# A change to a kernel

A Trainium2 kernel in raw Bass. Each change is traced through the code before it is run; then its result is given, and at the end why.

## The inputs

The reference program's inputs, by name, type and shape:

~~~text
x: float32 [4, 512, 512]
fside_BxSxS_0: float32 [4, 512, 512]
cond_512: float32 [4, 128]
L0_cond_w: float32 [512]
L0_cond_u: float32 [512]
L0_ffn_router_weight: float32 [64, 512]
L0_ffn_router_bias: float32 [64]
L0_ffn_expert_bias: float32 [64, 512]
L1_cond_w: float32 [512]
L1_cond_u: float32 [512]
L1_ffn_lut: float32 [16]
L1_ffn_gate_idx: int32 [1376, 512]
L1_ffn_up_idx: int32 [1376, 512]
L1_ffn_down_idx: int32 [512, 1376]
~~~

## The kernel

This version passes the check below. Parts that the changes do not touch are left out, as marked.

~~~python
from contextlib import ExitStack
import concourse.bass as bass
from concourse import mybir
F32 = mybir.dt.float32
F32R = mybir.dt.float32r
I32 = mybir.dt.int32
I16 = mybir.dt.int16
U8 = mybir.dt.uint8
ALU = mybir.AluOpType
ACT = mybir.ActivationFunctionType
P = 128
B, T, C = 4, 512, 512
CC = C // P
E = 64
# ... lines 15 to 27 left out
def build(nc, x, k, cond, w, u, router_w, router_b, expert_b, lut, idx, y):
    ctx = ExitStack()
    with ctx:
        def sb(name, shape, dt=F32, into=ctx):
            return into.enter_context(nc.sbuf_tensor(name, shape, dt))
        def ps(name):
            return ctx.enter_context(nc.psum_tensor(name, [P, T], F32))
        def sem(name):
            return ctx.enter_context(nc.semaphore(name))
        x1_dram = nc.dram_tensor("x1_scratch", (B, CC, P, T), F32, kind="Internal").ap()
        xh = sb("xh", [P, CC, T], F32R)
        xl = sb("xl", [P, CC, T], F32R)
        base1 = sb("base1", [P, CC, T])
        act_h = [sb(f"act_h{p}", [P, T]) for p in range(2)]
        hh = [sb(f"hh{p}", [P, T], F32R) for p in range(2)]
        hl = [sb(f"hl{p}", [P, T], F32R) for p in range(2)]
        rw = sb("rw", [P, CC, E])
        rb = sb("rb", [P, E])
        eb = sb("eb", [E, C])
        ones = sb("ones", [P, P])
        ident = sb("ident", [P, P])
        cond_t = sb("cond_t", [P, B])
        w_in = sb("w_in", [P, 2 * CC])
        u_in = sb("u_in", [P, 2 * CC])
        tf = sb("tf", [P, 4, B])
        dec0 = sb("dec0", [P, 2, 2 * CC])
        dec = sb("dec", [P, B, 2 * CC])
        osc = sb("osc", [P, B])
# ... lines 56 to 61 stand in the diff
        lut_in = sb("lut_in", [P, 16])
        lut_d = sb("lut_d", [P, 8])
        ps_g, ps_u, ps_a, ps_b = ps("ps_g"), ps("ps_u"), ps("ps_a"), ps("ps_b")
        ps_d = [ps(f"ps_d{c}") for c in range(CC)]
        consts_in = sem("consts_in")
        late_consts_in = sem("late_consts_in")
        pool_consts = sem("pool_consts")
        cond_sum = sem("cond_sum")
        setup_exp = sem("setup_exp")
        setup_dve = sem("setup_dve")
# ... lines 72 to 74 left out
        held = {n: sem(f"held_{n}") for n in ("act", "dve", "pool", "pe", "sp")}
        idx_in = [sem("idx_in0"), sem("idx_in1")]
        idx_narrow = sem("idx_narrow")
        bits03_ready = sem("bits03_ready")
        bits12_ready = sem("bits12_ready")
        leaves_act = sem("leaves_act")
        leaves_pool = sem("leaves_pool")
        pairs_done = sem("pairs_done")
        fours_done = sem("fours_done")
        weight_full = sem("weight_full")
# ... lines 85 to 91 stand in the diff
            silu_done h_full h_hi h_lo down_done bank_done down_used""".split()
        S = {n: sem(n) for n in names}
        nums = sorted(s.num for s in S.values())
        assert nums == list(range(nums[0], nums[0] + len(nums)))
        cleared = range(nums[0], nums[-1] + 1)
        def hold(eng, name, s, value):
            eng.wait_ge(s, value)
            eng.sem_inc(held[name], 1)
        def begin_round(eng, name, n):
            if not isinstance(n, int) or n > 0:
                hold(eng, name, go, n)
# ... lines 103 to 114 left out
        v["wh"] = sb("wh", [P, FJ, WJ], F32R)
        v["wl"] = sb("wl", [P, FJ, WJ], F32R)
        block_lookup(nc, v)
        block_rounds(nc, v, [("loop", 2, B - 2), (B, B - 1, None)])
def row(a, b, c):
    return a.rearrange("b c p t -> (b c p) t")[bass.ds((b * CC + c) * P, P), :]
class Products:
    def __init__(self, nc, v):
        self.nc, self.S = nc, v["S"]
        self.v = v
    def exact(self, out, terms):
        ops = [(a, m) for (ah, al, mh, ml) in terms for (a, m) in ((ah, mh), (al, mh), (ah, ml))]
        for n, (a, m) in enumerate(ops):
            ins = self.nc.tensor.matmul(out, a, m, start=n == 0, stop=n == len(ops) - 1)
        return ins
# ... lines 130 to 141 left out
    def down(self, pe, j):
        wh, wl, hh, hl, ps_d = (self.v[n] for n in ("wh", "wl", "hh", "hl", "ps_d"))
        pe.wait_ge(self.S["h_lo"], j + 1)
        K = P if j < FJ - 1 else FLAST
        for c in range(CC):
            s = slice((2 * CC + c) * P, (2 * CC + c + 1) * P)
            for n, (a, m) in enumerate(((wh, hh), (wl, hh), (wh, hl))):
                ins = self.nc.tensor.matmul(ps_d[c][:, :], a[0:K, j, s], m[j % 2][0:K, :],
                                            start=(j == 0 and n == 0), stop=(j == FJ - 1 and n == 2))
            if j == FJ - 1:
                ins.then_inc(self.S["bank_done"], 1)
        if j < FJ - 1:
            ins.then_inc(self.S["down_done"], 1)
# ... lines 155 to 160 left out
    def hidden(self, wait, j, q):
# ... lines 162 to 164 left out
        self.nc.vector.tensor_tensor(h, h, self.v["ps_u"][:, :], ALU.mult).then_inc(self.S["h_full"], 1)
# ... lines 166 to 175 left out
    def fetch_x1(self, sp, b, x1b):
        for c in range(CC):
            sp.dma_start(x1b[c][:, :], row(self.v["x1_dram"], b, c)).then_inc(self.S["x1_back"], 16)
    def store_y(self, sp, b, x1b):
        for c in range(CC):
            sp.wait_ge(self.S["down_used"], c + 1)
            sp.dma_start(row(self.v["y"], b, c), x1b[c][:, :]).then_inc(self.v["y_out"], 16)
    def add_x1(self, dve, x1b):
        dve.wait_ge(self.S["x1_back"], 16 * CC)
        for c in range(CC):
            dve.wait_ge(self.S["bank_done"], c + 1)
            self.nc.vector.tensor_tensor(x1b[c][:, :], x1b[c][:, :], self.v["ps_d"][c][:, :],
                                         ALU.add).then_inc(self.S["down_used"], 1)
# ... lines 189 to 196 left out
    def input_lo(self, eng, of, chunks):
        for c in chunks:
            eng.wait_ge(self.S["x_hi"], c + 1)
            of.tensor_tensor(self.v["xl"][:, c, :], self.v["base1"][:, c, :], self.v["xh"][:, c, :].bitcast(F32),
                             ALU.subtract).then_inc(self.S["x_lo"], 1)
def block_first(nc, v):
    sb, S, begin_round, end_round, next_round = (v[n] for n in "sb S begin_round end_round next_round".split())
# ... lines 204 to 222 left out
    with ExitStack() as tmp:
        def t(name, shape, dt=F32):
            return sb(f"{name}_first", shape, dt, tmp)
        kb = [[t(f"kb{r}{c}", [P, T]) for c in range(CC)] for r in range(R2)]
# ... lines 227 to 242 left out
        def _(sp):
            def load(a, dst, sems, r, c):
                sp.dma_start(dst[r][c][:, :], row(a, r, c)).then_inc(sems[r][c], 16)
            load(k, kb, k_first, 0, 0)
            load_constants(nc, v, sp, late=False)
            load(x, xb, x_first, 0, 0)
            for c in range(1, CC):
                load(k, kb, k_first, 0, c)
                load(x, xb, x_first, 0, c)
            load_constants(nc, v, sp, late=True)
            for c in range(CC):
                load(k, kb, k_first, 1, c)
# ... lines 255 to 257 left out
            for n in range(R2 * CC):
                r, c = divmod(n, CC)
                sp.wait_ge(S["x1_ready"], n + 1)
                sp.dma_start(row(x1_dram, r, c), x1s[c][:, :]).then_inc(v["x1_first"][c], 16)
# ... lines 262 to 265 left out
        def _(act):
            def ek_of(r, c):
                act.wait_ge(S["k_capped"], r * CC + c + 1)
                nc.scalar.activation(ek[c][:, :], ek[c][:, :], ACT.Exp).then_inc(S["ek_ready"], 1)
            def eu_of(u):
                r, i, c, layer = unit(u)
                act.wait_ge(k_first[r][c], 16)
                if u >= NQ:
                    act.wait_ge(S["den_sum"], u - NQ + 1)
                    act.wait_ge(S["lifted"], u - NQ + 1)
                n = layer * CC + c
                nc.scalar.activation(eu[u % NQ][:, :], kb[r][c][:, :], ACT.Exp,
                                     bias=u_in[:, n:n + 1]).then_inc(S["e_ready"], 1)
# ... lines 279 to 286 left out
            ek_of(0, 0)
            eu_of(0)
            ek_of(0, 1)
            sigmoid_x(0)
            nc.scalar.preload_act_table_set("natural_log_exp_and_others")
            for u in range(U):
                r, i, c, layer = unit(u)
                q = u % NQ
                if u + 1 < U:
                    eu_of(u + 1)
                if chunk_at(u + 2):
                    ek_of(*chunk_at(u + 2))
# ... lines 299 to 302 left out
                if i == 6:
                    act.wait_ge(S["top_done"], r + 1)
                    for n in range(TT):
                        ins = nc.scalar.activation(exps[:, n, :], logits[:, n, :], ACT.Exp,
                                                   bias=neg_max[:, n:n + 1], accum_out=zsum[:, n:n + 1])
                    ins.then_inc(S["exps_done"], 1)
# ... lines 309 to 317 left out
                nc.scalar.activation(rec[q][:, :], rec[q][:, :], ACT.Exp, scale=-1.0).then_inc(S["recip_done"], 1)
                if i == 5 and r + 1 < R2:
                    sigmoid_x(r + 1)
                    nc.scalar.preload_act_table_set("natural_log_exp_and_others")
                if u == HU + 3:
                    for c1 in range(CC):
                        sigmoid_x1(0, c1)
                    nc.scalar.preload_act_table_set("natural_log_exp_and_others")
# ... lines 326 to 332 left out
        def _(pool):
            def refine(u):
# ... lines 335 to 338 left out
                nc.gpsimd.tensor_tensor(dr[q][:, :], den[q][:, :], rec[q][:, :], ALU.mult).then_inc(S["newton"], 1)
            def weigh(r, c):
                pool.wait_ge(k_first[r][c], 16)
                pool.wait_ge(S["ek_ready"], r * CC + c + 1)
                if r >= 1:
                    pool.wait_ge(S["num_scans"], 2 * (HU * (r - 1) + CC + c + 1))
                nc.gpsimd.tensor_tensor(ekv[c][:, :], ek[c][:, :], kb[r][c][:, :], ALU.mult).then_inc(S["ekv_ready"], 1)
            def gate_base0(u):
                r, i, c, layer = unit(u)
                if layer == 0:
                    pool.wait_ge(S["ratio_done"], u + 1)
                    pool.wait_ge(S["t0_ready"], r * CC + c + 1)
                    nc.gpsimd.tensor_tensor(base0[r][:, c, :], base0[r][:, c, :], quo[u % NQ][:, :],
                                            ALU.mult).then_inc(S["base0_ready"], 1)
            constants_pool(nc, v, pool)
            weigh(0, 0)
            for u in range(U):
                r, i, c, layer = unit(u)
# ... lines 357 to 362 left out
                nc.gpsimd.tensor_tensor(ev[q][:, :], eu[q][:, :], kb[r][c][:, :], ALU.mult).then_inc(S["lifted"], 1)
                if layer == 1:
                    pool.wait_ge(S["num_scans"], 2 * (u + 1))
                    nc.gpsimd.tensor_tensor(fn[q][:, 0:T - 1], fn[q][:, 0:T - 1], bn[q][:, 0:T - 1],
                                            ALU.add).then_inc(S["num_half"], 1)
# ... lines 368 to 379 left out
        def _(pe):
            def add(out, m, n, first, last):
                return nc.tensor.matmul(out[:, 0:n], ident[:, :], m[:, 0:n], start=first, stop=last)
            def total_den(u):
# ... lines 384 to 387 left out
                add(out, fd[q], T, True, False)
                add(out, bd[q], T - 1, False, False)
                pe.wait_ge(S["e_capped"], u + 1)
                add(out, eu[q], T, False, True).then_inc(S["den_sum"], 1)
            def total_num(u):
                r, i, c, layer = unit(u)
                q, out = u % NQ, ps_num[u % 2]
                if layer == 0:
# ... lines 396 to 400 left out
                add(out, fn[q], T, True, False)
                if layer == 0:
                    add(out, bn[q], T - 1, False, False)
                pe.wait_ge(S["lifted"], u + 1)
                add(out, ev[q], T, False, True).then_inc(S["num_sum"], 1)
            def mix(r, c):
# ... lines 407 to 413 left out
                add(ps_mix[c % 2], xb[r][c], T, True, False)
# ... lines 415 to 417 left out
            for u in range(U):
                r, i, c, layer = unit(u)
                if i == 7:
                    pe.wait_ge(S["picked"], r + 1)
                    for n in range(TT):
                        ins = nc.tensor.transpose(ps_b[0:E, n * P:(n + 1) * P], picked[:, n, :], ident[:, :])
                    ins.then_inc(S["pick_done"], 1)
                total_den(u)
                if i == 5:
                    pe.wait_ge(v["late_consts_in"], 64)
                    pe.wait_ge(S["base0_ready"], (r + 1) * CC)
                    for n in range(TT):
                        for c1 in range(CC):
                            ins = nc.tensor.matmul(ps_a[:, n * E:(n + 1) * E], base0[r][:, c1, n * P:(n + 1) * P],
                                                   rw[:, c1, :], start=c1 == 0, stop=c1 == CC - 1)
                    ins.then_inc(S["logits_done"], 1)
# ... lines 434 to 441 left out
        def _(dve):
            V = nc.vector
            def cap(r, c):
                dve.wait_ge(k_first[r][c], 16)
                if r >= 1:
                    dve.wait_ge(S["den_scans"], 2 * (HU * (r - 1) + CC + c + 1))
                    dve.wait_ge(S["ekv_ready"], CC * (r - 1) + c + 1)
                V.tensor_scalar(ek[c][:, :], kb[r][c][:, :], KMAX, None, ALU.min).then_inc(S["k_capped"], 1)
            def scan_pair(src, fwd, bwd, d, done):
                V.tensor_tensor_scan(fwd[:, :], d.to_broadcast([P, T]), src[:, :], 0.0, ALU.mult,
                                     ALU.add).then_inc(done, 1)
                V.tensor_tensor_scan(bwd[:, T - 2::-1], src[:, T - 1:0:-1], d.to_broadcast([P, T - 1]), 0.0, ALU.add,
                                     ALU.mult).then_inc(done, 1)
            def finish(u):
                r, i, c, layer = unit(u)
# ... lines 457 to 461 left out
                V.scalar_tensor_tensor(out=quo[q][:, :], in0=ps_num[u % 2][:, :], scalar=osc2[:, r:r + 1],
                                       in1=rec[q][:, :], op0=ALU.mult, op1=ALU.mult).then_inc(S["quotient"], 1)
                dve.wait_ge(S["quotient"], u + 1)
                dve.wait_ge(S["newton"], u + 1)
                dst = (quo[q][:, :], base1_of[r][:, c, :])[layer]
                V.scalar_tensor_tensor(out=dst, in0=dr[q][:, :], scalar=2.0, in1=quo[q][:, :], op0=ALU.subtract,
                                       op1=ALU.mult).then_inc(S["ratio_done"], 1)
            def mixture(r, c):
                n = r * CC + c
                dve.wait_ge(S["spread_done"], r + 1)
                V.tensor_tensor(base0[r][:, c, :], base0[r][:, c, :], ps_a[:, :], ALU.mult).then_inc(S["mix_half"], 1)
# ... lines 473 to 476 left out
                V.tensor_tensor(x1s[c][:, :], base0[r][:, c, :], ps_mix[c % 2][:, :], ALU.add).then_inc(S["x1_ready"], 1)
            def gate_base1(r, c):
                dve.wait_ge(S["t1_ready"], r * CC + c + 1)
                dve.wait_ge(S["ratio_done"], (r + 1) * HU)
                V.tensor_tensor(base1_of[r][:, c, :], base0[r][:, c, :], base1_of[r][:, c, :],
                                ALU.mult).then_inc(S["base1_ready"], 1)
            chain = [0]
            def link(ins):
                chain[0] += 1
                ins.then_inc(S["l0_chain"], 1)
            def linked():
                dve.wait_ge(S["l0_chain"], chain[0])
            def find_top():
                dve.wait_ge(S["logits_done"], r + 1)
                dve.wait_ge(v["late_consts_in"], 64)
                link(V.tensor_tensor(logits[:, :, :], ps_a[:, 0:TT * E].rearrange("p (t e) -> p t e", e=E),
                                     rb[:, None, :].to_broadcast([P, TT, E]), ALU.add))
# ... lines 494 to 497 left out
                V.tensor_scalar(neg_max[:, :], top8[:, :, 0], -1.0, None, ALU.mult).then_inc(S["top_done"], 1)
# ... lines 499 to 502 left out
            def weigh_top():
# ... lines 504 to 506 left out
                link(V.tensor_tensor(picked[:, :, :], marked[:, :, :], exps[:, :, :], ALU.mult))
                linked()
                V.tensor_tensor(picked[:, :, :], picked[:, :, :], zinv[:, :, None].to_broadcast([P, TT, E]),
                                ALU.mult).then_inc(S["picked"], 1)
# ... lines 511 to 513 left out
            for u in range(U):
                r, i, c, layer = unit(u)
                q = u % NQ
                d = dec[:, r, layer * CC + c:layer * CC + c + 1]
                dve.wait_ge(S["ek_ready"], r * CC + c + 1)
# ... lines 519 to 523 left out
                dve.wait_ge(S["ekv_ready"], r * CC + c + 1)
# ... lines 525 to 556 left out
    V.tensor_scalar(v["bits03"][p][:, :], v["idx16"][p][:, :], 5, 0x100 + BIT0, ALU.logical_shift_left,
                    ALU.bitwise_and).then_inc(v["bits03_ready"], 1)
def narrow_idx(nc, v, p):
    nc.scalar.activation(v["idx16"][p][:, :], v["idx_sb"][p][:, :], ACT.Copy).then_inc(v["idx_narrow"], 1)
def block_lookup(nc, v):
    sb = v["sb"]
    (idx, wh, wl, lut_in, lut_d, hold) = (v[n] for n in "idx wh wl lut_in lut_d hold".split())
    (idx_in, idx_narrow, bits03_ready, bits12_ready, leaves_act, leaves_pool, pairs_done, fours_done, weight_full,
     weight_hi, weight_lo) = (v[n] for n in ("idx_in idx_narrow bits03_ready bits12_ready leaves_act leaves_pool "
                                             "pairs_done fours_done weight_full weight_hi weight_lo").split())
# ... lines 567 to 574 stand in the diff
        odd = [sb(f"leaf_{n}", [P, SB], F32, tmp) for n in (1, 3, 5, 7)]
        even = [[sb(f"leaf{p}_{n}", [P, SB], F32, tmp) for n in (0, 2, 4, 6)] for p in range(2)]
        x1b = [sb(f"x1b{c}", [P, T], F32, tmp) for c in range(CC)]
        def leaf(p, n):
            return odd[n // 2] if n % 2 else even[p][n // 2]
        def bit(p, n):
            pair = (bits12 if n in (1, 2) else bits03)[p][:, :].bitcast(U8).rearrange("p (n two) -> p n two", two=2)
            return pair[:, :, n // 2]
        wh_flat = wh[:, :, :].rearrange("p j n -> p (j n)")
        wl_flat = wl[:, :, :].rearrange("p j n -> p (j n)")
# ... lines 585 to 589 left out
                    step(3 * j + part, (3 * q + part) % 2, j, q, part)
            for j in range(3):
                chunk(j, j % 2)
            with eng.Fori(0, (FJ - 3) // 2) as it:
                for jj in range(2):
                    chunk(2 * it + (3 + jj), 1 - jj)
        def at_least(j, n):
            return not isinstance(j, int) or j >= n
        @block.sync
# ... lines 599 to 604 stand in the diff
            chunks(sp, step)
# ... lines 606 to 627 stand in the diff
            def wait(sm, val):
                hold(act, "act", sm, val)
            def narrow(s, p):
                wait(idx_in[p], 8 * (s - p) + 16)
                narrow_idx(nc, v, p)
            begin_round(act, "act", ROUND)
            leaves(wait, nc.scalar, 0, 0, ACT_LEAVES, leaves_act)
            nc.scalar.preload_act_table_set("silu_and_others")
            def step(s, p, j, q, part):
                wait(bits12_ready, s + 1)
                narrow(s + 2, p)
                leaves(wait, nc.scalar, s + 1, 1 - p, ACT_LEAVES, leaves_act)
# ... lines 640 to 643 left out
                wait(weight_full, s + 1)
                nc.scalar.activation(wh_flat[:, bass.ds(s * SB, SB)], leaf(p, 0)[:, :],
# ... lines 646 to 652 left out
        def _(pool):
            def wait(sm, val):
                hold(pool, "pool", sm, val)
            begin_round(pool, "pool", ROUND)
            leaves(wait, nc.gpsimd, 0, 0, POOL_LEAVES, leaves_pool)
            def step(s, p, j, q, part):
                leaves(wait, nc.gpsimd, s + 1, 1 - p, POOL_LEAVES, leaves_pool)
# ... lines 660 to 662 left out
                nc.gpsimd.tensor_tensor(wl_flat[:, bass.ds(s * SB, SB)], leaf(p, 0)[:, :],
                                        wh_flat[:, bass.ds(s * SB, SB)].bitcast(F32), ALU.subtract).then_inc(weight_lo, 1)
# ... lines 665 to 669 left out
        def _(pe):
            begin_round(pe, "pe", ROUND)
            for j in range(FJ):
                pe.wait_ge(weight_lo, 3 * j + 1)
                prod.gate(pe, j)
                pe.wait_ge(weight_lo, 3 * j + 2)
# ... lines 676 to 678 left out
            pe.wait_ge(weight_lo, 3 * FJ)
# ... lines 680 to 682 left out
        def _(dve):
            V = nc.vector
            def wait(sm, val):
                hold(dve, "dve", sm, val)
            def select(p, a, n):
                return V.copy_predicated(leaf(p, a)[:, :], bit(p, n), leaf(p, a + (1 << (n - 1)))[:, :])
# ... lines 689 to 693 left out
            def step(s, p, j, q, part):
# ... lines 695 to 697 left out
                select(p, 0, 1).then_inc(pairs_done, 1)
                wait(idx_narrow, s + 2)
                if at_least(s, 1):
                    wait(weight_full, s)
                take_bits03(V, v, 1 - p)
                for a in (2, 4, 6):
                    select(p, a, 1).then_inc(pairs_done, 1)
                wait(pairs_done, 4 * s + 2)
# ... lines 706 to 708 left out
                wait(pairs_done, 4 * s + 4)
# ... lines 710 to 712 left out
                select(p, 0, 3).then_inc(weight_full, 1)
# ... lines 714 to 716 left out
            prod.add_x1(dve, x1b)
            end_round(dve)
def block_rounds(nc, v, rounds):
    sb, S, hold = v["sb"], v["S"], v["hold"]
    begin_round, end_round, next_round = v["begin_round"], v["end_round"], v["next_round"]
    (x, k, x1_dram, rw, rb, eb, ones, ident, u_in, dec, osc, base1) = (
        v[n] for n in "x k x1_dram rw rb eb ones ident u_in dec osc base1".split())
    ps_a, ps_b, y_out = v["ps_a"], v["ps_b"], v["y_out"]
    prod = Products(nc, v)
# ... lines 726 to 734 stand in the diff
        fd = [t(f"fd{p}", [P, T]) for p in range(2)]
        bd = [t(f"bd{p}", [P, T]) for p in range(2)]
        fn = [t(f"fn{p}", [P, T]) for p in range(2)]
        bn = [t(f"bn{p}", [P, T]) for p in range(2)]
        xs = [v["idx_sb"][p][:, :].bitcast(F32) for p in range(2)]
        top8 = t("top8", [P, TT, 8])
        neg_max = t("neg_max", [P, TT])
        zsum = t("zsum", [P, TT])
        zinv = t("zinv", [P, TT])
# ... lines 744 to 750 left out
        def run(eng, body):
            for number, g, r in rounds:
                if number == "loop":
                    first, count = g, r
                    with eng.Fori(0, count) as it:
                        body(it + first, it + (first - 1), it + first)
                else:
                    body(number, g, r)
        @block.sync
        def _(sp):
# ... lines 761 to 773 stand in the diff
                    for c in range(2):
                        sp.dma_start(xs[c][:, :], row(x, r, c)).then_inc(S[f"xb_in{c}"], 16)
# ... lines 776 to 784 stand in the diff
                            sp.wait_ge(S["t1_ready"], c - 1)
                            sp.dma_start(xs[c % 2][:, :], row(x, r, c)).then_inc(S[f"xb_in{c % 2}"], 16)
                        if c >= 1:
                            store_x1(r, c - 1)
                    store_x1(r, CC - 1)
                if r is None:
# ... lines 791 to 796 stand in the diff
            sp.wait_ge(y_out, 16 * CC)
            run(sp, body)
            sp.wait_ge(y_out, 16 * B * CC)
        @block.scalar
        def _(act):
            def ek_of(c):
                act.wait_ge(S["k_capped"], c + 1)
# ... lines 804 to 811 stand in the diff
                nc.scalar.activation(eu[i % 2][:, :], kb[c % 2][:, :], ACT.Exp,
                                     bias=u_in[:, n:n + 1]).then_inc(S["e_ready"], 1)
            def tanh_x(c):
                act.wait_ge(S[f"x_in{c}"], 16)
                nc.scalar.activation(base0[:, c, :], base0[:, c, :], ACT.Tanh, scale=0.5).then_inc(S["t0_ready"], 1)
# ... lines 817 to 822 stand in the diff
                        prod.split_hi(act.wait_ge, j - 1, (j - 1) % 2, j >= 3)
                    if rec and 0 < j < HU - 1:
                        eu_of(j + 1)
                        if j % 2 == 1:
                            ek_of(j // 2 + 1)
                    if R and j == 8:
                        act.wait_ge(S["top_done"], 1)
                        for n in range(TT):
                            ins = nc.scalar.activation(exps[:, n, :], logits[:, n, :], ACT.Exp,
                                                       bias=neg_max[:, n:n + 1], accum_out=zsum[:, n:n + 1])
                        ins.then_inc(S["exps_done"], 1)
                    if R and j == 9:
                        act.wait_ge(S["pick_done"], 1)
                        nc.scalar.activation(picked_t, ps_b[0:E, :], ACT.Copy).then_inc(S["picked_t"], 1)
                    if G and j < FJ:
                        prod.silu(act.wait_ge, j, j % 2, j >= 2)
                    if G and R and j < CC:
                        tanh_x(j)
                    if R and j in (9, 10, 11):
                        for c1 in {9: (0, 1), 10: (2, 3), 11: ()}[j]:
                            act.wait_ge(S["x1_ready"], c1 + 1)
                            nc.scalar.activation(base0[:, c1, :], xs[c1 % 2][:, :], ACT.Tanh,
                                                 scale=0.5).then_inc(S["t1_ready"], 1)
# ... lines 846 to 855 stand in the diff
                        nc.scalar.activation(fd[j % 2][:, :], fd[j % 2][:, :], ACT.Exp,
                                             scale=-1.0).then_inc(S["recip_done"], 1)
                if R:
                    prod.input_hi(act, True, fresh=True)
                end_round(act)
            run(act, body)
        @block.gpsimd
        def _(pool):
            def refine(i):
                pool.wait_ge(S["recip_done"], i + 1)
                nc.gpsimd.tensor_tensor(bd[i % 2][:, :], bd[i % 2][:, :], fd[i % 2][:, :],
                                        ALU.mult).then_inc(S["newton"], 1)
            def weigh(c):
                pool.wait_ge(S["ek_ready"], c + 1)
                if c >= 2:
                    pool.wait_ge(S["num_scans"], 4 * (c - 1))
                nc.gpsimd.tensor_tensor(ekv[c % 2][:, :], ek[c % 2][:, :], kb[c % 2][:, :],
                                        ALU.mult).then_inc(S["ekv_ready"], 1)
            def body(number, g, r):
# ... lines 875 to 881 stand in the diff
                    q = j % 2
                    rec = R and j < HU
                    if G and j >= 1:
                        prod.split_lo(pool.wait_ge, j - 1, (j - 1) % 2)
                    if rec:
                        pool.wait_ge(S["den_part"], j + 1)
                        nc.gpsimd.tensor_tensor(fd[q][:, 0:T - 1], fd[q][:, 0:T - 1], bd[q][:, 0:T - 1],
                                                ALU.add).then_inc(S["den_sum"], 1)
                    if R and 1 <= j <= HU:
                        refine(j - 1)
                    if rec:
                        pool.wait_ge(S["num_scans"], 2 * (j + 1))
                        nc.gpsimd.tensor_tensor(fn[q][:, 0:T - 1], fn[q][:, 0:T - 1], bn[q][:, 0:T - 1],
                                                ALU.add).then_inc(S["num_sum"], 1)
                        pool.wait_ge(S["num_sum"], j + 1)
                        pool.wait_ge(S["lifted"], j + 1)
                        nc.gpsimd.tensor_tensor(fn[q][:, :], fn[q][:, :], eu[q][:, :],
                                                ALU.add).then_inc(S["num_full"], 1)
                        if layer == 1 and c + 1 < CC:
                            weigh(c + 1)
                    if R and j in (9, 10, 11):
                        for c1 in {9: (0, 1), 10: (2, 3), 11: ()}[j]:
                            pool.wait_ge(S["mixed"], c1 + 1)
                            pool.wait_ge(S[f"xb_in{c1 % 2}"], 16 * (c1 // 2 + 1))
                            nc.gpsimd.tensor_tensor(xs[c1 % 2][:, :], base0[:, c1, :], xs[c1 % 2][:, :],
                                                    ALU.add).then_inc(S["x1_ready"], 1)
                if R:
# ... lines 909 to 912 left out
        def _(pe):
# ... lines 914 to 920 left out
            def body(number, g, r):
                G, R = g is not None, r is not None
                begin_round(pe, "pe", number)
                for j in range(FJ):
                    if R and j == 9:
# ... lines 926 to 929 left out
                    if R and j == 10:
# ... lines 931 to 933 left out
                    if R and j == 9:
                        mix(1)
                    if R and j == 10:
# ... lines 937 to 939 left out
                    if R and j == 7:
                        pe.wait_ge(S["base0_ready"], CC)
                        for n in range(TT):
                            for c in range(CC):
                                ins = nc.tensor.matmul(ps_a[:, n * E:(n + 1) * E], base0[:, c, n * P:(n + 1) * P],
                                                       rw[:, c, :], start=c == 0, stop=c == CC - 1)
                        ins.then_inc(S["logits_done"], 1)
                    if R and j == 8:
                        pe.wait_ge(S["picked"], 1)
                        for n in range(TT):
                            ins = nc.tensor.transpose(ps_b[0:E, n * P:(n + 1) * P], picked[:, n, :], ident[:, :])
                        ins.then_inc(S["pick_done"], 1)
                    if G and j >= 1:
                        prod.down(pe, j - 1)
                if G:
                    prod.down(pe, FJ - 1)
                end_round(pe)
            run(pe, body)
        @block.vector
# ... lines 959 to 966 stand in the diff
                V.tensor_tensor_scan(fwd[:, :], d.to_broadcast([P, T]), src[:, :], 0.0, ALU.mult,
                                     ALU.add).then_inc(done, 1)
                V.tensor_tensor_scan(bwd[:, T - 2::-1], src[:, T - 1:0:-1], d.to_broadcast([P, T - 1]), 0.0, ALU.add,
                                     ALU.mult).then_inc(done, 1)
            def finish(i):
                c, layer = divmod(i, 2)
                q = i % 2
                dve.wait_ge(S["num_full"], i + 1)
                dve.wait_ge(S["recip_done"], i + 1)
                V.scalar_tensor_tensor(out=fn[q][:, :], in0=fn[q][:, :], scalar=osc_cur[:, 0:1], in1=fd[q][:, :],
                                       op0=ALU.mult, op1=ALU.mult).then_inc(S["quotient"], 1)
                dve.wait_ge(S["quotient"], i + 1)
                dve.wait_ge(S["newton"], i + 1)
                dst = (fn[q][:, :], base1[:, c, :])[layer]
                V.scalar_tensor_tensor(out=dst, in0=bd[q][:, :], scalar=2.0, in1=fn[q][:, :], op0=ALU.subtract,
                                       op1=ALU.mult).then_inc(S["ratio_done"], 1)
                if layer == 0:
                    dve.wait_ge(S["ratio_done"], i + 1)
                    dve.wait_ge(S["t0_ready"], c + 1)
                    V.scalar_tensor_tensor(out=base0[:, c, :], in0=base0[:, c, :], scalar=1.0, in1=dst, op0=ALU.add,
                                           op1=ALU.mult).then_inc(S["base0_ready"], 1)
            def recurrence(j, G, g):
                c, layer = divmod(j, 2)
                q = j % 2
                d = dec_cur[:, layer * CC + c:layer * CC + c + 1]
                if G and j == 1:
                    hold(dve, "dve", y_out, 16 * CC * g)
# ... lines 994 to 996 left out
                dve.wait_ge(S["ek_ready"], c + 1)
# ... lines 998 to 1000 left out
                V.scalar_tensor_tensor(out=fd[q][:, :], in0=eu[q][:, :], scalar=EXP_KMAX, in1=fd[q][:, :],
                                       op0=ALU.min, op1=ALU.add).then_inc(S["den_part"], 1)
                V.scalar_tensor_tensor(out=eu[q][:, :], in0=eu[q][:, :], scalar=EXP_KMAX, in1=kb[c % 2][:, :],
                                       op0=ALU.min, op1=ALU.mult).then_inc(S["lifted"], 1)
                dve.wait_ge(S["ekv_ready"], c + 1)
# ... lines 1006 to 1010 left out
                if layer == 0 and c + 1 < CC:
                    cap(c + 1)
            def body(number, g, r):
                G, R = g is not None, r is not None
                begin_round(dve, "dve", number)
                if R:
                    V.tensor_copy(dec_cur[:, :], dec[:, bass.ds(r, 1), :].rearrange("p b n -> p (b n)")
                                  ).then_inc(S["cur_ready"], 1)
                    V.tensor_copy(osc_cur[:, :], osc[:, bass.ds(r, 1)]).then_inc(S["cur_ready"], 1)
                    cap(0)
                    dve.wait_ge(S["cur_ready"], 2)
                for j in range(FJ + 1):
                    if G and j >= 1:
                        prod.hidden(dve.wait_ge, j - 1, (j - 1) % 2)
                    if R and j < HU:
                        recurrence(j, G, g)
                    if R and j == HU:
                        finish(HU - 1)
                        top_k()
                    if R and j in (9, 10, 11):
                        for c1 in {9: (0, 1), 10: (2, 3), 11: ()}[j]:
                            mixture(c1)
                        for c1 in {9: (), 10: (0, 1), 11: (2, 3)}[j]:
                            dve.wait_ge(S["t1_ready"], c1 + 1)
                            V.scalar_tensor_tensor(out=base1[:, c1, :], in0=base0[:, c1, :], scalar=1.0,
                                                   in1=base1[:, c1, :], op0=ALU.add,
                                                   op1=ALU.mult).then_inc(S["base1_ready"], 1)
                if R:
# ... lines 1039 to 1042 left out
            def top_k():
                chain = [0]
                def link(ins):
                    chain[0] += 1
                    ins.then_inc(S["l0_chain"], 1)
# ... lines 1048 to 1051 left out
                link(V.tensor_tensor(logits, ps_a[:, 0:TT * E].rearrange("p (t e) -> p t e", e=E),
                                     rb[:, None, :].to_broadcast([P, TT, E]), ALU.add))
# ... lines 1054 to 1057 left out
                V.tensor_scalar(neg_max[:, :], top8[:, :, 0], -1.0, None, ALU.mult).then_inc(S["top_done"], 1)
# ... lines 1059 to 1063 left out
                link(V.reciprocal(zinv[:, :], zsum[:, :]))
                linked()
                link(V.tensor_tensor(picked, marked, exps, ALU.mult))
                linked()
                V.tensor_tensor(picked, picked, zinv[:, :, None].to_broadcast([P, TT, E]),
                                ALU.mult).then_inc(S["picked"], 1)
            def mixture(c):
                if c == 0:
                    dve.wait_ge(S["spread_done"], 1)
                V.tensor_tensor(base0[:, c, :], base0[:, c, :], ps_a[:, :], ALU.mult).then_inc(S["mix_half"], 1)
# ... lines 1074 to 1080 stand in the diff
    for n, dst in (big if late else small).items():
        src = v[n]
        if n in ("lut", "router_b"):
            src = src.to_broadcast([P, src.shape[1]])
        if n == "router_w":
            sp.dma_start(dst[:, :, :], src).then_inc(v["late_consts_in"], 16)
        elif late:
            sp.dma_start(dst[:, :], src).then_inc(v["late_consts_in"], 16)
        else:
            sp.dma_start(dst[:, :], src).then_inc(v["consts_in"], 16)
def constants_act(nc, v, act):
# ... lines 1092 to 1094 left out
    nc.scalar.activation(tf[:, 0, :], ps_a[:, 0:B], ACT.Exp, scale=-1.0).then_inc(setup_exp, 1)
    nc.scalar.activation(dec0[:, 0, :], w_in[:, :], ACT.Exp).then_inc(setup_exp, 1)
    act.wait_ge(setup_exp, 2)
    nc.scalar.activation(dec0[:, 1, :], dec0[:, 0, :], ACT.Exp, scale=-1.0).then_inc(setup_exp, 1)
# ... lines 1099 to 1105 left out
def constants_pe(nc, v, pe):
    pe.wait_ge(v["consts_in"], 48)
    pe.wait_ge(v["pool_consts"], 3)
    nc.tensor.matmul(v["ps_a"][:, 0:B], v["ones"][:, :], v["cond_t"][:, :], start=True,
                     stop=True).then_inc(v["cond_sum"], 1)
def constants_dve(nc, v, dve, late):
    tf, dec, dec0, osc, osc2, setup_dve = (v[n] for n in "tf dec dec0 osc osc2 setup_dve".split())
    chain = [4 if late else 0]
    def link(ins):
        chain[0] += 1
        ins.then_inc(setup_dve, 1)
        dve.wait_ge(setup_dve, chain[0])
    def decay(b):
        link(nc.vector.tensor_scalar(dec[:, b, :], dec0[:, 1, :], tf[:, 3, b:b + 1], None, ALU.mult))
    if not late:
        dve.wait_ge(v["setup_exp"], 3)
        link(nc.vector.tensor_scalar(tf[:, 1, :], tf[:, 0, :], 1.0, None, ALU.add))
        link(nc.vector.reciprocal(tf[:, 2, :], tf[:, 1, :]))
        link(nc.vector.tensor_scalar(tf[:, 3, :], tf[:, 2, :], 0.5, 0.5, ALU.mult, ALU.add))
        decay(0)
    else:
        link(nc.vector.tensor_scalar(osc2[:, :], tf[:, 2, :], -0.2, -0.8, ALU.mult, ALU.add))
        link(nc.vector.tensor_scalar(osc[:, :], tf[:, 2, :], -0.1, -0.4, ALU.mult, ALU.add))
        for b in range(1, B):
            decay(b)
def constants_lut(nc, v, dve):
    lut_d, lut_in, lut_diff = v["lut_d"], v["lut_in"], v["lut_diff"]
    dve.wait_ge(v["late_consts_in"], 64)
    pair = lut_in[:, :].rearrange("p (n two) -> p n two", two=2)
    nc.vector.tensor_tensor(lut_d[:, :], pair[:, :, 1], pair[:, :, 0], ALU.subtract).then_inc(lut_diff, 1)
    dve.wait_ge(lut_diff, 1)
    nc.vector.tensor_scalar(lut_d[:, :], lut_d[:, :], 1.0 / BIT0, None, ALU.mult)
def kernel(**inputs):
    import numpy as np
    import concourse.bacc as bacc
    from concourse.bass_utils import run_bass_kernel_spmd
    a = {n: np.asarray(v) for n, v in inputs.items()}
    def columns(v):
        return v.reshape(CC, P).T
    def chunked(idx):
        idx = np.pad(idx, ((0, FJ * P - F), (0, 0)))
        return idx.reshape(FJ, P, CC, P).transpose(0, 3, 2, 1).reshape(FJ, P, CC * P)
    down = np.pad(a["L1_ffn_down_idx"], ((0, 0), (0, FJ * P - F))).T.reshape(FJ, P, C)
    idx = np.concatenate([chunked(a["L1_ffn_gate_idx"]), chunked(a["L1_ffn_up_idx"]), down], axis=2)
    idx = idx.reshape(FJ, P, WJ // SB, SB).transpose(0, 2, 1, 3).reshape(NS, P, SB)
# ... lines 1151 to 1157 stand in the diff
        "router_w": a["L0_ffn_router_weight"].T.reshape(CC, P, E).transpose(1, 0, 2),
        "router_b": a["L0_ffn_router_bias"].reshape(1, E),
        "expert_b": a["L0_ffn_expert_bias"],
        "lut": a["L1_ffn_lut"].reshape(1, 16),
        "idx": idx,
    }
    arrays = {n: np.ascontiguousarray(v) for n, v in arrays.items()}
    nc = bacc.Bacc("TRN2", target_bir_lowering=False, num_devices=1, dynamic_dma_scratch_size=1024)
    aps = {n: nc.dram_tensor(f"in_{n}", v.shape, mybir.dt.from_np(v.dtype), kind="ExternalInput").ap()
           for n, v in arrays.items()}
    y = nc.dram_tensor("y", (B, CC, P, T), F32, kind="ExternalOutput").ap()
# ... lines 1169 to 1171 left out
    return np.ascontiguousarray(out.reshape(B, C, T).transpose(0, 2, 1))
~~~

## The check

Each version is built for the chip and then run in the instruction-level simulator with its race detector on. The run must end, and the outputs must be finite and agree with the reference within bounds. A version can fail by a data race, a semaphore race, a deadlock, NaN or inf, wrong values, a read of memory that it has not written, or a refusal by the build. The simulator fills memory that was never written with NaN and refuses most reads of bytes that still belong to an earlier tile.

## Change 1, to the kernel above

~~~diff
--- before.py
+++ after.py
@@ -56,6 +56,7 @@
         osc2 = sb("osc2", [P, B])
         dec_cur = sb("dec_cur", [P, 2 * CC])
         osc_cur = sb("osc_cur", [P, 1])
+        kb = [sb(f"kb{p}", [P, T]) for p in range(2)]
         idx_sb = [sb(f"idx_sb{p}", [P, SB], I32) for p in range(2)]
         idx16 = [sb(f"idx16_{p}", [P, SB], I16) for p in range(2)]
         bits03 = [sb(f"bits03_{p}", [P, SB], I16) for p in range(2)]
@@ -85,7 +86,7 @@
         weight_hi = sem("weight_hi")
         weight_lo = sem("weight_lo")
         y_out = sem("y_out")
-        names = """k_in0 k_in1 x_in0 x_in1 x_in2 x_in3 xb_in0 xb_in1 x1_out0 x1_out1 x1_back cur_ready k_capped ek_ready ekv_ready
+        names = """k_ahead k_in0 k_in1 x_in0 x_in1 x_in2 x_in3 xb_in0 xb_in1 x1_out0 x1_out1 x1_back cur_ready k_capped ek_ready ekv_ready
             e_ready e_capped t0_ready den_scans den_part num_scans num_half den_sum num_sum den_ready lifted num_full ln_done
             recip_done newton quotient ratio_done base0_ready logits_done l0_chain top_done exps_done picked picked_t
             pick_done spread_done mix_done mix_half mixed x1_ready t1_ready base1_ready x_hi x_lo gate_done up_done
@@ -567,8 +568,8 @@
     begin_round, end_round, next_round = v["begin_round"], v["end_round"], v["next_round"]
     prod = Products(nc, v)
     ROUND = 1
-    ACT_LEAVES = ((2, 4), (1,), (0,))
-    POOL_LEAVES = ((6,), (3, 5, 7), ())
+    ACT_LEAVES = (2, 4, 6, 1, 0)
+    POOL_LEAVES = (3, 5, 7)
     with ExitStack() as tmp:
         idx_sb, idx16, bits03 = v["idx_sb"], v["idx16"], v["bits03"]
         bits12 = [sb(f"bits12_{p}", [P, SB], I16, tmp) for p in range(2)]
@@ -599,6 +600,7 @@
         def _(sp):
             begin_round(sp, "sp", ROUND)
             prod.fetch_x1(sp, 0, x1b)
+            load_k_ahead(v, sp, 2)
             def step(s, p, j, q, part):
                 sp.wait_ge(idx_narrow, s + 1)
                 sp.dma_start(idx_sb[p][:, :], idx_flat[bass.ds((s + 2) * P, P), :]).then_inc(idx_in[p], 16)
@@ -606,22 +608,21 @@
             sp.wait_ge(idx_in[0], 16 * ((NS + 3) // 2))
             sp.wait_ge(idx_in[1], 16 * ((NS + 2) // 2))
             prod.store_y(sp, 0, x1b)
+            sp.wait_ge(v["S"]["k_ahead"], 32)
             next_round(sp)
         def leaves(wait, of, s, p, which, done):
-            first = isinstance(s, int) and s == 0
             wait(bits03_ready, s + 1)
-            for these, (sm, count) in zip(which, ((weight_full, s - 1), (pairs_done, 4 * s), (weight_lo, s - 1))):
-                if not these:
-                    continue
-                if not isinstance(count, int) or count > 0:
+            for n in which:
+                sm, count = ((pairs_done, 4 * s - 4 + (n + 1) // 2) if n % 2 else
+                             (weight_full, s - 1) if n else (weight_lo, s - 1))
+                if not isinstance(count, int) or (count > 0 and s > 0):
                     wait(sm, count)
-                for n in these:
-                    args = (leaf(p, n)[:, :], bit(p, 0))
-                    if of is nc.scalar:
-                        ins = of.activation(*args, ACT.Identity, bias=lut_in[:, 2 * n:2 * n + 1],
-                                            scale=lut_d[:, n:n + 1])
-                    else:
-                        ins = of.tensor_scalar(*args, lut_d[:, n:n + 1], lut_in[:, 2 * n:2 * n + 1], ALU.mult, ALU.add)
+                args = (leaf(p, n)[:, :], bit(p, 0))
+                if of is nc.scalar:
+                    ins = of.activation(*args, ACT.Identity, bias=lut_in[:, 2 * n:2 * n + 1],
+                                        scale=lut_d[:, n:n + 1])
+                else:
+                    ins = of.tensor_scalar(*args, lut_d[:, n:n + 1], lut_in[:, 2 * n:2 * n + 1], ALU.mult, ALU.add)
             ins.then_inc(done, 1)
         @block.scalar
         def _(act):
@@ -726,9 +727,8 @@
     with ExitStack() as tmp:
         def t(name, shape, dt=F32):
             return sb(f"{name}_rounds", shape, dt, tmp)
-        dec_cur, osc_cur = v["dec_cur"], v["osc_cur"]
+        dec_cur, osc_cur, kb = v["dec_cur"], v["osc_cur"], v["kb"]
         base0 = t("base0", [P, CC, T])
-        kb = [t(f"kb{p}", [P, T]) for p in range(2)]
         ek = [t(f"ek{p}", [P, T]) for p in range(2)]
         ekv = [t(f"ekv{p}", [P, T]) for p in range(2)]
         eu = [t(f"eu{p}", [P, T]) for p in range(2)]
@@ -761,13 +761,9 @@
             def store_x1(r, c):
                 sp.wait_ge(S["x1_ready"], c + 1)
                 sp.dma_start(row(x1_dram, r, c), xs[c % 2][:, :]).then_inc(S[f"x1_out{c % 2}"], 16)
-            def load_k(r, c):
-                sp.dma_start(kb[c % 2][:, :], row(k, r, c)).then_inc(S[f"k_in{c % 2}"], 16)
             def body(number, g, r):
                 begin_round(sp, "sp", number)
                 if r is not None:
-                    load_k(r, 0)
-                    load_k(r, 1)
                     for c in range(CC):
                         sp.dma_start(base0[:, c, :], row(x, r, c)).then_inc(S[f"x_in{c}"], 16)
                 if r is not None:
@@ -776,9 +772,10 @@
                     for c in range(2, CC):
                         sp.wait_ge(S["lifted"], 2 * (c - 1))
                         sp.wait_ge(S["ekv_ready"], c - 1)
-                        load_k(r, c)
+                        sp.dma_start(kb[c % 2][:, :], row(k, r, c)).then_inc(S[f"k_in{c % 2}"], 16)
                     sp.wait_ge(S["ratio_done"], HU)
                     prod.fetch_x1(sp, g, x1b)
+                    load_k_ahead(v, sp, r + 1)
                     for c in range(CC):
                         if c >= 2:
                             sp.wait_ge(S[f"x1_out{c % 2}"], 16)
@@ -791,6 +788,7 @@
                     prod.fetch_x1(sp, g, x1b)
                 prod.store_y(sp, g, x1b)
                 if r is not None:
+                    sp.wait_ge(S["k_ahead"], 32)
                     sp.wait_ge(S["x1_out0"], 32)
                     sp.wait_ge(S["x1_out1"], 32)
                 next_round(sp)
@@ -804,8 +802,8 @@
                 nc.scalar.activation(ek[c % 2][:, :], ek[c % 2][:, :], ACT.Exp).then_inc(S["ek_ready"], 1)
             def eu_of(i):
                 c, layer = divmod(i, 2)
-                if layer == 0:
-                    act.wait_ge(S[f"k_in{c % 2}"], 16 * (c // 2 + 1))
+                if layer == 0 and c >= 2:
+                    act.wait_ge(S[f"k_in{c % 2}"], 16)
                 if i >= 2:
                     act.wait_ge(S["num_full"], i - 1)
                 n = layer * CC + c
@@ -817,6 +815,11 @@
             def body(number, g, r):
                 G, R = g is not None, r is not None
                 begin_round(act, "act", number)
+                if R:
+                    nc.scalar.preload_act_table_set("natural_log_exp_and_others")
+                    ek_of(0)
+                    eu_of(0)
+                    eu_of(1)
                 for j in range(FJ + 1):
                     rec = R and j < HU
                     if G and j >= 1:
@@ -846,10 +849,6 @@
                     if rec:
                         if G:
                             nc.scalar.preload_act_table_set("natural_log_exp_and_others")
-                        if j == 0:
-                            ek_of(0)
-                            eu_of(0)
-                            eu_of(1)
                         act.wait_ge(S["den_ready"], j + 1)
                         nc.scalar.activation(fd[j % 2][:, :], bd[j % 2][:, :], ACT.Ln).then_inc(S["ln_done"], 1)
                         act.wait_ge(S["ln_done"], j + 1)
@@ -875,7 +874,6 @@
                 G, R = g is not None, r is not None
                 begin_round(pool, "pool", number)
                 if R:
-                    pool.wait_ge(S["k_in0"], 16)
                     weigh(0)
                 for j in range(FJ + 1):
                     c, layer = divmod(j, 2)
@@ -959,8 +957,8 @@
         def _(dve):
             V = nc.vector
             def cap(c):
-                dve.wait_ge(S[f"k_in{c % 2}"], 16 * (c // 2 + 1))
                 if c >= 2:
+                    dve.wait_ge(S[f"k_in{c % 2}"], 16)
                     dve.wait_ge(S["ekv_ready"], c - 1)
                 V.tensor_scalar(ek[c % 2][:, :], kb[c % 2][:, :], KMAX, None, ALU.min).then_inc(S["k_capped"], 1)
             def scan_pair(src, fwd, bwd, d, done):
@@ -1074,7 +1072,11 @@
                 dve.wait_ge(S["mix_half"], c + 1)
                 dve.wait_ge(S["mix_done"], c + 1)
                 V.tensor_tensor(base0[:, c, :], base0[:, c, :], ps_b[:, :], ALU.add).then_inc(S["mixed"], 1)
+            hold(dve, "dve", y_out, 16 * CC)
             run(dve, body)
+def load_k_ahead(v, sp, r):
+    for c in range(2):
+        sp.dma_start(v["kb"][c][:, :], row(v["k"], r, c)).then_inc(v["S"]["k_ahead"], 16)
 def load_constants(nc, v, sp, late):
     small = {"cond": v["cond_t"], "w": v["w_in"], "u": v["u_in"]}
     big = {"lut": v["lut_in"], "router_b": v["rb"], "expert_b": v["eb"], "router_w": v["rw"]}
@@ -1151,7 +1153,7 @@
     idx = np.pad(idx, ((0, 2), (0, 0), (0, 0)))
     arrays = {
         "x": a["x"].transpose(0, 2, 1).reshape(B, CC, P, T),
-        "k": a["fside_BxSxS_0"].transpose(0, 2, 1).reshape(B, CC, P, T),
+        "k": np.pad(a["fside_BxSxS_0"].transpose(0, 2, 1).reshape(B, CC, P, T), ((0, 1), (0, 0), (0, 0), (0, 0))),
         "cond": a["cond_512"].T,
         "w": np.concatenate([columns(a["L0_cond_w"]), columns(a["L1_cond_w"])], axis=1),
         "u": np.concatenate([columns(a["L0_cond_u"]), columns(a["L1_cond_u"])], axis=1),
~~~

### Trace

**1. The diff, hunk by hunk.**
- Hunk 1: `kb0`, `kb1` ([P, 512] F32, 2 KiB each) become persistent SBUF.
- Hunk 2: semaphore `k_ahead` joins `S` and the cleared range.
- Hunk 3: ACT takes leaves 2, 4, 6, 1, 0; Pool takes 3, 5, 7.
- Hunk 4: the lookup's SP issues `load_k_ahead(v, sp, 2)`.
- Hunk 5: SP waits `k_ahead` 32 before `next_round`; `leaves` gets one wait per leaf.
- Hunk 6: `kb` leaves the rounds' temporaries.
- Hunks 7 to 9: SP no longer loads chunks 0 and 1; it loads r + 1 after `ratio_done`, and waits 32 at the end.
- Hunks 10 to 12: ACT drops early `k_in` waits; `ek_of(0)`, `eu_of(0)`, `eu_of(1)` move before the j loop.
- Hunks 13 and 14: Pool and DVE drop `k_in` waits for chunks 0 and 1.
- Hunk 15: DVE holds on `y_out`; helper added.
- Hunk 16: `k` is padded to five rows.

**2. Space.** Is there room in the lookup with 4096 more bytes per partition? `xh`, `xl`, `base1` give 24576; `act_h`, `hh`, `hl` 12288; `rw`, `rb`, `eb`, `ones`, `ident` 4352; the small tiles 500; `kb` 4096; `idx_sb`, `idx16`, `bits03` 8192: 54004. With FJ = 11 and WJ = 1536, `wh` and `wl` add 135168: 189172. The lookup's temporaries are 2048 + 8192 + 16384 + 8192 = 34816, total 223988. The rounds block holds 189172 + 8192 + seven pairs of 4096 = 226036 plus small tiles. That total is unchanged by the move, and it fitted. So the lookup fits. The first block's temporaries are partly left out, so its total cannot be formed.

**3. Leaf waits, odd leaves.** These are single-buffered. Does `4 * s - 4 + (n + 1) // 2` name the select that reads each? DVE increments `pairs_done` in the order a = 0, 2, 4, 6, and `select(p, a, 1)` reads leaf a + 1.
- s = 0: counts are at most 0, so no wait; nothing was read before.
- s = 1: leaf 1 waits 1, leaf 3 waits 2, leaf 5 waits 3, leaf 7 waits 4: exactly the selects of step 0.
- s = 17: leaf 5 waits 67 = 64 + 3, the third select of step 16.
- s = 33: leaf 7 waits 132 = 4·33, the last select.

One engine increments the semaphore, so no other increment can meet the count.

**4. Leaf waits, even leaves.** `even[p]` was last used by step s − 2. `weight_full >= s - 1` means steps 0 to s − 2 passed `select(p, 0, 3)`, the last reader of leaf 4 after 2 and 6. Leaf 0 is also read by ACT's own high split and by Pool's `ALU.subtract`, and its wait stays `weight_lo >= s - 1`. For s = 2 these are 1 and 1. Leaf 6, now ACT's, has the `weight_full` wait Pool had.

**5. Does DVE still wait for leaf 6 before reading it?** Lines 695 to 697 are left out. Between the printed `select(p, 0, 1)` and the select of 6 there is no wait on either leaf semaphore. `select(p, 0, 1)` needs leaves 0 and 1, both ACT's in either version, and `leaves_act` is incremented on ACT's last leaf, 0, which follows 6. The Trainium skill's PSUM page states that ScalarE's queue is strict FIFO. Any wait covering leaf 0 covers 6.

**6. Can the new order deadlock?** ACT step s, inside `leaves(s+1)`, needs `bits03_ready` s + 2, `weight_full` s, `pairs_done` 4s + 1 and `weight_lo` s. DVE step s gives the first and third using leaves of s, produced a step earlier, and `idx_narrow` s + 2, reached by ACT at step s − 1. `weight_lo` s comes from Pool step s − 1. Pool step s needs at most `pairs_done` 4s + 4, from the same DVE step. No edge returns to an unfinished ACT leaf.

**7. Operands.** Leaf 6 on ACT reads uint8 in SBUF with `bias=lut_in[:, 12:13]` and `scale=lut_d[:, 6:7]`, both [P, 1] F32: the same form as leaves 2 and 4.

**8. First reads of `kb`.** Who writes before round 2 reads? `load_k_ahead(v, sp, 2)` issues two DMAs of 16 each; `sp.wait_ge(v["S"]["k_ahead"], 32)` stands before `next_round(sp)`. The DMA page states that only the full increment shows all data landed; 32 is the whole of both, so a mixture of partial counts cannot satisfy it. Engines enter round 2 through `hold(eng, name, go, n)`. The body of `next_round` is left out; only SP calls it, and others call `end_round`, so `go` follows SP's wait. `v["kb"]` depends on how `v` is made, also left out; `dec_cur`, likewise defined only by a local line, is read through `v`.

**9. The loop.** Iterations have r = 2 and 3. For r = 2, `load_k_ahead(v, sp, 3)`; for r = 3 it reads row 4, which the pad provides: rows 2048 to 2303 of 2560. Nothing uses that data. Final round 4 has r None, so neither loads nor waits.

**10. Overwriting `kb` mid-round.** SP waits `ratio_done` 8. Chunks 2 and 3 are the last contents; their readers are `cap`, ACT's `eu_of`, Pool's `weigh` and DVE's `lifted` instruction. DVE waits `ekv_ready` in each recurrence, `num_full` in `finish` follows Pool's wait on `lifted`, and `lifted` reads the `eu` ACT made. All precede `finish(7)`. Is `x1b`, fetched at the same moment, perhaps another name for `kb`? Its definition is left out. Inside the rounds, printed code guards reuse against the y stores only through DVE's hold at `j == 1`, while the old `load_k` wrote `kb` at the start of a round without `y_out`; an alias seems unlikely, but this does not exclude it.

**11. `k_in` counts.** Now chunk 2 gives `k_in0` 16 and chunk 3 gives `k_in1` 16 per round; `cap` and `eu_of` wait 16 for c ≥ 2. Consistent, and chunks 0 and 1 need nothing after `go`.

**12. The removed waits guarded reused addresses.** Lookup's `x1b` is still being read by the y stores when its space becomes the rounds' `ek`, `eu` and so on. Previously SP's `y_out` wait came before the k load. Now `hold(dve, "dve", y_out, 16 * CC)` precedes `run`. DVE then writes `ek` in `cap(0)`; ACT's `ek_of(0)` waits `k_capped`, and `eu_of` follows it on ACT; Pool's `weigh(0)` waits `ek_ready`. SP's loads of `base0` follow its own wait. Every first write stands behind 64. Later y stores need `down_used` from DVE, so cannot contribute to that 64.

**13. Earlier ACT instructions.** `ek_of(0)` needs only DVE's `cap(0)`, which precedes DVE's j loop; no circular wait. The Silu at j = 0 now comes after the exp set was loaded, as at j = 1 it always came after Ln and Exp of j = 0. The preload before Ln at j = 0 remains. `eu_of(1)` writes `eu[1]`, free after `go`.

**14. Weighing.** No fault was found in the printed lines. Unseen are `next_round`, the first block's full space, and any use of `held` counts. The riskiest new access is DVE's `cap(0)` write over addresses the y stores read, closed by `hold(dve, "dve", y_out, 16 * CC)`. The forecast is a pass.

Verdict before the run: it passes the check (chance of passing: 87 in 100).

### Result

The version passed the check.

## Why change 1 passed

A near version failed with a data race:

~~~text
RaceCondition: Single-core race (core 0)
WRITE(fn0_rounds) without proper synchronization with prior op READ(x1b1) that updates y_out to 32, but this WRITE only waited on y_out >= 0. The prior op is SDMA packets on HWDGE queue of SP (qSPDynamicHW) engines 0,1,2,3,4,5,6,7,8,9,10,11,12,13,14,15 (#73 on engine 0).
Prior Instruction I-1357 :  SP DMACopy wait:S[down_used]>=2 out=[dt.float32@y_set+65536:[[512, 128], [1, 512]]] in=[dt.float32@x1b1_set:[[512, 128], [1, 512]]] queue=qSPDynamicHW mode=Copy oob_is_err=True cce_op=AluOpType.bypass single_packet=False ant_dge_precooked=True  update:S[y_out]+=16
[cut]
~~~

From that version to this one:

~~~diff
--- before.py
+++ after.py
@@ -569,6 +569,6 @@
     prod = Products(nc, v)
     ROUND = 1
-    ACT_LEAVES = ((2, 4), (1,), (0,))
-    POOL_LEAVES = ((6,), (3, 5, 7), ())
+    ACT_LEAVES = (2, 4, 6, 1, 0)
+    POOL_LEAVES = (3, 5, 7)
     with ExitStack() as tmp:
         idx_sb, idx16, bits03 = v["idx_sb"], v["idx16"], v["bits03"]
@@ -612,18 +612,16 @@
             next_round(sp)
         def leaves(wait, of, s, p, which, done):
-            first = isinstance(s, int) and s == 0
             wait(bits03_ready, s + 1)
-            for these, (sm, count) in zip(which, ((weight_full, s - 1), (pairs_done, 4 * s), (weight_lo, s - 1))):
-                if not these:
-                    continue
-                if not isinstance(count, int) or count > 0:
+            for n in which:
+                sm, count = ((pairs_done, 4 * s - 4 + (n + 1) // 2) if n % 2 else
+                             (weight_full, s - 1) if n else (weight_lo, s - 1))
+                if not isinstance(count, int) or (count > 0 and s > 0):
                     wait(sm, count)
-                for n in these:
-                    args = (leaf(p, n)[:, :], bit(p, 0))
-                    if of is nc.scalar:
-                        ins = of.activation(*args, ACT.Identity, bias=lut_in[:, 2 * n:2 * n + 1],
-                                            scale=lut_d[:, n:n + 1])
-                    else:
-                        ins = of.tensor_scalar(*args, lut_d[:, n:n + 1], lut_in[:, 2 * n:2 * n + 1], ALU.mult, ALU.add)
+                args = (leaf(p, n)[:, :], bit(p, 0))
+                if of is nc.scalar:
+                    ins = of.activation(*args, ACT.Identity, bias=lut_in[:, 2 * n:2 * n + 1],
+                                        scale=lut_d[:, n:n + 1])
+                else:
+                    ins = of.tensor_scalar(*args, lut_d[:, n:n + 1], lut_in[:, 2 * n:2 * n + 1], ALU.mult, ALU.add)
             ins.then_inc(done, 1)
         @block.scalar
@@ -1075,4 +1073,5 @@
                 dve.wait_ge(S["mix_done"], c + 1)
                 V.tensor_tensor(base0[:, c, :], base0[:, c, :], ps_b[:, :], ALU.add).then_inc(S["mixed"], 1)
+            hold(dve, "dve", y_out, 16 * CC)
             run(dve, body)
 def load_k_ahead(v, sp, r):
~~~

The weakest place is the hand-over from `block_lookup` to `block_rounds`. The y stores of round 1 still read the lookup's `x1b` tiles while the rounds' temporaries take over that SBUF.

In the passing kernel, DVE's first write to those temporaries, `cap(0)`, waited on `k_in0`. SP issued that load only after `sp.wait_ge(y_out, 16 * CC)`, so the wait carried over to DVE. The change loads chunks 0 and 1 in the round before and drops that wait. SP's own `y_out` wait then no longer covers DVE.

`hold(dve, "dve", y_out, 16 * CC)` before `run(dve, body)` restores the order: four stores of 16 make 64. ACT's `ek_of(0)` follows through `k_capped` and Pool's `weigh(0)` through `ek_ready`.

The near version lacks that line. Its message names the pair: a write of `fn0_rounds`, which waited only for `y_out >= 0`, against a store reading `x1b1`, which raises `y_out` to 32. The write is likely the forward scan of the first recurrence; its call is left out. The existing hold at `j == 1` comes after that trip.

The rule, from the message, is that a compute engine's write into reused memory must wait for the DMA still reading it. The skill's DMA page adds that only the full count shows completion.

On a chip. No chip run of this version is shown, and a pass in the simulator leaves that open.

The trace in hindsight. The forecast was right. Step 12 decided it: it found that the removed `k_in` waits had also guarded the reused addresses, and that the new hold replaces them. The near version's message confirms this, but it names `fn0_rounds`, not the `cap(0)` write of step 14. Steps 12 and 14 misplace the overlap: by the printed order and sizes, with both blocks' temporaries starting at one address, `x1b` begins 26624 bytes in, where the second `bd` tile, `fn` and the first `bn` tile lie, while `ek` and `eu` lie over the lookup's leaves, which the y stores do not read. The hold still closes the real pair, because every later DVE write follows it.

Steps 2, 5, 8, 10 and 13 rested partly on left-out lines: the first block's space and the sizes, DVE's leaf waits, `next_round`, the definition of `x1b`, and the silu body. Step 10's dismissal of an alias was an inference from the old load. For the simulator, the pass settles the space, the leaf waits, the order behind `go` and the reuse of `kb`.

To carry over. When a load is moved to an earlier round and its waits are dropped, list what else those waits ordered, above all DMAs still reading memory that the next block's tiles reuse, and find the line on each engine that orders it now.
